# A change to a kernel

A Trainium2 kernel in raw Bass. Each change is traced through the code before it is run; then its result is given, and at the end why.

## The inputs

From the reference program:

~~~python
kernel_name = 'mk_seq_preln_d2_jaxref_r8_1499e8'
~~~

The reference program's inputs, by name, type and shape:

~~~text
L0_attn_hidden_states: float32 [4, 1024, 128]
L0_attn_wq: float32 [128, 128]
L0_attn_bq: float32 [128]
L0_attn_wk: float32 [128, 128]
L0_attn_bk: float32 [128]
L0_attn_wv: float32 [128, 128]
L0_attn_bv: float32 [128]
L0_attn_wo: float32 [128, 128]
L0_attn_bo: float32 [128]
L0_attn_wfq: float32 [128, 128]
L0_attn_bfq: float32 [128]
L0_attn_wfg: float32 [128, 128]
L0_attn_bfg: float32 [128]
L0_attn_up: float32 [16, 1, 8]
L0_attn_uz: float32 [16, 1, 8]
L0_ffn_gate_w: float32 [64, 128]
L0_ffn_gate_b: float32 [64]
L0_ffn_w1: float32 [64, 88, 128]
L0_ffn_w2: float32 [64, 128, 88]
L0_ffn_w3: float32 [64, 88, 128]
L0_ffn_ws1: float32 [176, 128]
L0_ffn_ws2: float32 [128, 176]
L0_ffn_ws3: float32 [176, 128]
L1_attn_ln1_g: float32 [128]
L1_attn_ln1_b: float32 [128]
L1_attn_wq: float32 [128, 128]
L1_attn_wk: float32 [128, 128]
L1_attn_wv: float32 [128, 128]
L1_attn_wo: float32 [128, 128]
L1_attn_bo: float32 [128]
L1_attn_ln2_g: float32 [128]
L1_attn_ln2_b: float32 [128]
L1_attn_w_ff1: float32 [128, 512]
L1_attn_b_ff1: float32 [512]
L1_attn_w_ff2: float32 [512, 128]
L1_attn_b_ff2: float32 [128]
L1_attn_w_d: float32 [128, 128]
L1_attn_b_d: float32 [128]
L1_ffn_router_w: float32 [8, 128]
L1_ffn_gate_w: float32 [8, 128, 256]
L1_ffn_gate_b: float32 [8, 256]
L1_ffn_up_w: float32 [8, 128, 256]
L1_ffn_up_b: float32 [8, 256]
L1_ffn_down_w: float32 [8, 256, 128]
L1_ffn_down_b: float32 [8, 128]
~~~

## The kernel

This version passes the check below. Parts that the changes do not touch are left out, as marked.

~~~python
from contextlib import ExitStack
import concourse.bass as bass
from concourse import mybir
F32 = mybir.dt.float32
F32R = mybir.dt.float32r
BF16 = mybir.dt.bfloat16
I32 = mybir.dt.int32
U32 = mybir.dt.uint32
ALU = mybir.AluOpType
ACT = mybir.ActivationFunctionType
X_AXIS = mybir.AxisListType.X
P = 128
D = 128
B, S = 4, 1024
NT = B * S // P
TB = S // P
# ... lines 17 to 21 left out
START = 1
# ... lines 23 to 25 left out
    def __init__(self, eng, sem, base=0, alone=False):
        self.eng, self.sem, self.base, self.alone, self.n = eng, sem, base, alone, 0
# ... lines 28 to 37 left out
def project_batches(nc, t, sem, ps):
    ctx = ExitStack()
    with ctx:
        def sb(name, shape, dt=F32):
            return ctx.enter_context(nc.sbuf_tensor(name, shape, dt))
# ... lines 43 to 48 left out
        stats = sb("stats", [P, TB, 6])
        mv = sb("mv", [P, TB, 2])
# ... lines 51 to 64 left out
        loaded, st_own, own, rst, trd, turned, xts, act, pe = (sem("p1_" + n) for n in (
# ... lines 66 to 121 left out
        def _(dve):
# ... lines 123 to 132 left out
            def normalise(b):
                dve.wait_ge(rst, b + 1)
                for i in range(TB):
                    last = dve.tensor_scalar(xn[:, i, :], X[:, b * TB + i, :], mv[:, i, 0:1],
                                             rstd[:, i:i + 1], ALU.subtract, ALU.mult)
                last.then_inc(trd, 1)
# ... lines 139 to 280 left out
def attend(nc, t, sem, ps):
    ctx = ExitStack()
    with ctx:
        def sb(name, shape, dt=F32):
            return ctx.enter_context(nc.sbuf_tensor(name, shape, dt))
        STEPS = 16
# ... lines 287 to 311 left out
        FIRST = sorted(halves(0, "Q", 0) + halves(0, "K", 0) + maxima(0.1, 0) + halves(8.2, "Q", 1, 1)
# ... lines 313 to 326 left out
        NF, NE = len(FIRST), len(batch_events(False))
# ... lines 328 to 381 left out
        def _(e):
            def turned(b, kind, u, c):
                return START + (b * NG + u) * 4 + (2 if kind == "K" else 0) + c + 1
            def event(b, ev, n):
# ... lines 386 to 407 left out
                else:
# ... lines 409 to 412 left out
                    src = {"Q": qrow, "K": krow, "M": mrow}[kind]
# ... lines 414 to 418 left out
            def score_step(b, n):
                g, hf, kt, pair = n // 32, n // 16 % 2, n // 2 % 8, n % 2
# ... lines 421 to 428 left out
            def values_step(b, k):
                g, hf, kt = k // STEPS, k // 8 % 2, k % 8
# ... lines 431 to 549 left out
E0, K0, CAP, I0 = 64, 6, 64, 88
SI = 2 * I0
# ... lines 552 to 559 left out
def normalise_chunk(dve, out, src, mv, c):
    for k in range(CH):
        tile = c * CH + k
        last = dve.tensor_scalar(out[:, k, :], src[:, tile, :], mv[:, 0, bass.ds(tile, 1)],
                                 mv[:, 1, bass.ds(tile, 1)], ALU.subtract, ALU.mult)
    return last
def finish_stats(dve, s, stats, mv, tmp, n):
# ... lines 567 to 569 left out
    s.done(dve.tensor_scalar(mv[:, 0, :], mv[:, 0, :], 0.5, None, ALU.mult))
# ... lines 571 to 573 left out
    s.do(dve.tensor_tensor(mv[:, 1, :], tmp[:, 0, :], tmp[:, 1, :], ALU.add))
STATS_STEPS = 7
def output_projection(nc, t, sem, ps):
    ctx = ExitStack()
    with ctx:
        def sb(name, shape, dt=F32):
            return ctx.enter_context(nc.sbuf_tensor(name, shape, dt))
        wo, bo = sb("wo0", [P, D]), sb("bo0", [P, D])
        ctile = sb("ctile", [P, 2, CH, D])
        cT = sb("ctxTt", [P, 2, CH * P])
        stats, tmp = sb("stats3", [P, NT, 6]), sb("tmp3", [P, 2, NT])
        X, att, mv = t["X"], t["att"], t["mv"]
        loaded, biased, taken, turned, turned_sb, proj, added, own, varr = (sem("p3_" + n) for n in (
            "loaded", "x_biased", "ctx_taken", "turned", "turned_copied", "projected", "added",
            "dve_steps", "var_ready"))
        block = ctx.enter_context(nc.Block())
        @block.sync
        def _(sp):
            for counter in (turned, added):
# ... lines 593 to 598 stand in the diff
            with pool.Fori(0, NC) as c:
                pool.tensor_tensor(X[:, bass.ds(c * CH, CH), :], X[:, bass.ds(c * CH, CH), :],
                                   bo[:].unsqueeze(1).broadcast_to([P, CH, D]), ALU.add).then_inc(biased, 1)
            pool.wait_ge(own, STATS_STEPS)
            pool.tensor_tensor(mv[:, 1, :], mv[:, 1, :], t["neg_half"][:, 0:NT], ALU.pow).then_inc(varr, 1)
            pool.wait_ge(varr, 1)
        @block.scalar
        def _(a):
            def take(c, i):
                a.activation(ctile[:, i, :, :], att[:, bass.ds(c * CH, CH), :], ACT.Copy).then_inc(taken, 1)
            def body(c, i, first, last):
# ... lines 610 to 613 left out
                a.activation(cT[:, i, :], ps[i][:], ACT.Copy).then_inc(turned_sb, 1)
# ... lines 615 to 617 left out
        def _(e):
            e.wait_ge(loaded, 32)
# ... lines 620 to 624 left out
            def body(c, i, first, last_chunk):
                if not last_chunk:
                    turn(c + 1, 1 - i)
                e.wait_ge(turned_sb, c + 1)
                if not first:
                    e.wait_ge(added, START + c - 1)
                for k in range(CH):
                    last = e.matmul(ps[2 + i][:, k * D:(k + 1) * D], cT[:, i, k * P:(k + 1) * P], wo[:],
# ... lines 633 to 637 left out
        def _(dve):
            def statistics(c):
                for k in range(CH):
                    dve.bn_stats(stats[:, c * CH + k, :], X[:, c * CH + k, :]).then_inc(t["stat_sem"], 1)
            def body(c, i, first, last):
                dve.wait_ge(proj, c + 1)
                dve.wait_ge(biased, c + 1)
                xc = X[:, bass.ds(c * CH, CH), :]
                dve.tensor_tensor(xc, xc, ps[2 + i][:].rearrange("p (k d) -> p k d", k=CH),
                                  ALU.add).then_inc(added, 1)
                if not first:
                    dve.wait_ge(added, START + c)
                    statistics(c - 1)
            chunks(dve, body)
            dve.wait_ge(added, START + NC)
# ... lines 653 to 667 stand in the diff
        sc = sb("gsc", [P, CH, E0])
        sel, rep, mask = sb("sel", [P, CH, E0]), sb("rep", [P, CH, E0]), sb("mask", [P, CH, E0])
        top = sb("top", [P, CH, 8])
        keyrow = sb("keyrow", [P, CH, E0])
        zero = sb("gzero", [P, E0])
# ... lines 673 to 680 stand in the diff
        rows = t["rows"].rearrange("(c k p) r -> c p k r", k=CH, p=P)
        DVE_STEPS = 9 + 3 * CH
        FIRST = 1
        @block.sync
# ... lines 685 to 694 stand in the diff
                    sp.wait_ge(own, FIRST + (c + 1) * DVE_STEPS)
                    sp.dma_start(rows[c], xrow[:, i, :, :]).then_inc(stored, 16)
            sp.wait_ge(stored, START + 16 * NC)
        @block.scalar
        def _(a):
            def exponentials(c, i):
                a.wait_ge(own, FIRST + c * DVE_STEPS + 2)
                a.activation(xrow[:, i, :, D:D + E0], sc[:], ACT.Exp).then_inc(ex, 1)
            def body(c, i, first, last):
                a.wait_ge(up, c + 1)
                a.wait_ge(hrd, START + c)
                a.activation(silu[:], t["bank23"][0:I0, :], ACT.Silu).then_inc(sil, 1)
                if not last:
                    exponentials(c + 1, 1 - i)
            exponentials(0, 0)
# ... lines 710 to 716 stand in the diff
                    last = e.transpose(ps[0][:, k * P:(k + 1) * P], xrow[:, i, k, 0:D], t["ident"][:])
                last.then_inc(turned, 1)
            def gate(c, i, first=False):
                e.wait_ge(turned_sb, c + 1)
                if not first:
                    e.wait_ge(own, FIRST + (c - 1) * DVE_STEPS + 2)
                    stand_alone(e)
                for k in range(CH):
                    last = e.matmul(ps[1][:, k * E0:(k + 1) * E0], xnT[:, i, k * P:(k + 1) * P], gw[:],
                                    start=True, stop=True)
                last.then_inc(gat, 1)
            def turn_keys(c):
                e.wait_ge(own, FIRST + (c + 1) * DVE_STEPS)
                e.wait_ge(t["keys_in"], START + c)
                stand_alone(e)
                for k in range(CH):
                    last = e.transpose(ps[7][0:E0, k * P:(k + 1) * P], keyrow[:, k, :], t["ident"][:])
                last.then_inc(kt, 1)
            def down_rows(c, i):
                e.wait_ge(hrd, START + c + 1)
                e.wait_ge(ysum, START + c)
# ... lines 738 to 742 left out
                last.then_inc(down, 1)
            def body(c, i, first, last_chunk):
                e.wait_ge(turned_sb, c + 1)
                e.wait_ge(hrd, START + c)
# ... lines 747 to 750 left out
                last.then_inc(up, 1)
# ... lines 752 to 765 left out
        def _(dve):
# ... lines 767 to 769 left out
            def normalise(c, i):
                normalise_chunk(dve, xrow[:, i, :, 0:D], X, mv, c).then_inc(norm, 1)
            def turned_rows(c, i):
                dve.wait_ge(turned, c + 1)
                dve.tensor_copy(xnT[:, i, :], ps[0][:]).then_inc(turned_sb, 1)
            def logits(c, i):
                s = Steps(dve, own, FIRST + c * DVE_STEPS, alone=True)
                dve.wait_ge(gat, c + 1)
# ... lines 778 to 780 left out
            def picks(c, i, first):
                s = Steps(dve, own, FIRST + c * DVE_STEPS + 2, alone=True)
                score = xrow[:, i, :, D:D + E0]
                dve.wait_ge(ex, c + 1)
# ... lines 785 to 800 left out
                if not first:
                    dve.wait_ge(kt, START + c)
                s.do(dve.tensor_tensor(keyrow[:], mask[:], bc(tokv[:, bass.ds(c * CH, CH)]), ALU.mult))
                assert s.n == DVE_STEPS - 2
            def hidden(c, i):
                dve.wait_ge(sil, c + 1)
                dve.tensor_tensor(hid[:, i, :], silu[:], t["bank45"][0:I0, :], ALU.mult).then_inc(hrd, 1)
            def finish(c):
                dve.wait_ge(kt, START + c + 1)
                dve.tensor_copy(keys[:, bass.ds(c * CH * P, CH * P)], ps[7][0:E0, :])\
                    .then_inc(t["keys_in"], 1)
                dve.wait_ge(down, c + 1)
                xc = X[:, bass.ds(c * CH, CH), :]
                dve.tensor_tensor(xc, xc, ps[6][:].rearrange("p (k d) -> p k d", k=CH),
                                  ALU.add).then_inc(ysum, 1)
            def body(c, i, first, last):
                if not last:
                    if not first:
                        dve.wait_ge(stored, START + 16 * c)
                    normalise(c + 1, 1 - i)
# ... lines 821 to 823 left out
                hidden(c, i)
                if not last:
                    logits(c + 1, 1 - i)
                if not first:
                    finish(c - 1)
# ... lines 829 to 835 stand in the diff
            dve.wait_ge(t["keys_in"], START + NC)
def pick_slots(nc, t, sem, ps):
    ctx = ExitStack()
    with ctx:
        def sb(name, shape, dt=F32):
            return ctx.enter_context(nc.sbuf_tensor(name, shape, dt))
# ... lines 842 to 844 left out
        first = sb("firstk", [P, CAP])
        both = sb("bothk", [E0, 2 * CAP])
        both2 = sb("bothk2", [E0, 2 * CAP])
        found = sb("found", [E0, CAP])
        keys, slotv = t["keys"], t["slotv"]
        own, turned = sem("p5_dve_steps"), sem("p5_turned")
        block = ctx.enter_context(nc.Block())
        @block.vector
        def _(dve):
            s = Steps(dve, own)
            s.done(dve.tensor_copy(fold[0:E0, :], keys[:, 0:half]))
            s.do(dve.tensor_copy(fold[E0:P, :], keys[:, half:N_TOK]))
# ... lines 857 to 874 left out
        def _(e):
            e.wait_ge(own, t["pick_steps"] - 5)
            e.transpose(ps[0][0:CAP, 0:E0], found[:], t["ident"][0:E0, 0:E0]).then_inc(turned, 1)
def routed_experts(nc, t, sem, ps):
    ctx = ExitStack()
    with ctx:
        def sb(name, shape, dt=F32):
            return ctx.enter_context(nc.sbuf_tensor(name, shape, dt))
        GT = 4
        NGR = E0 // 2 // GT
# ... lines 885 to 896 left out
        dst = sb("dstf", [P, NGR * GT])
        w13, wd = ([sem(f"p6_{n}_weights_{i}") for i in range(2)] for n in ("up", "down"))
        (ixr, dxr, gth, turned, turned_sb, up, sil, hrd, down, own, sct, freed, yrd) = (
            sem("p6_" + n) for n in (
                "index_ready", "target_ready", "gathered", "turned", "turned_copied", "up_done",
                "silu_done", "hidden_ready", "down_done", "dve_steps", "scattered", "scatter_over",
                "y_ready"))
# ... lines 904 to 915 left out
        def _(sp):
            for counter in (up, down, yrd, hrd, freed):
                sp.sem_inc(counter, START)
            def body(g, i, before, last, pair):
                if before >= 2:
                    sp.wait_ge(up, START + g - 1)
                sp.dma_start(w1[:, i, :], t["w1T"][:, bass.ds(g * EG * I0, EG * I0)]).then_inc(w13[i], 16)
                sp.dma_start(w3[:, i, :], t["w3T"][:, bass.ds(g * EG * I0, EG * I0)]).then_inc(w13[i], 16)
# ... lines 924 to 1009 left out
        def _(dve):
# ... lines 1011 to 1031 left out
            def turned_rows(g):
                dve.wait_ge(turned, g + 1)
                dve.tensor_copy(xT[:], ps[0][:]).then_inc(turned_sb, 1)
            def results(g, i):
                dve.wait_ge(freed, START + g)
                dve.wait_ge(down, START + g + 1)
# ... lines 1038 to 1040 left out
            def body(g, i, before, last, pair):
                dve.wait_ge(sil, g + 1)
                dve.tensor_tensor(hid[:, i, :], silu[:], ps[2][0:I0, :], ALU.mult).then_inc(hrd, 1)
# ... lines 1044 to 1054 left out
FF = 4 * D
E1, F1 = 8, 256
KSCALE = DH1 ** -0.25
def rstd_of(pool, t, own, steps, ready):
    pool.wait_ge(own, steps)
    pool.tensor_tensor(t["mv"][:, 1, :], t["mv"][:, 1, :], t["neg_half"][:, 0:NT], ALU.pow).then_inc(ready, 1)
def expert_weights(nc, t, sb, sem):
    NF = F1 // P
# ... lines 1063 to 1066 left out
    w["loaded"], w["split_high"], w["split"] = (sem("w7_" + n) for n in ("loaded", "high_parts", "low_parts"))
    def load(sp):
        for dst, n in (("gate7", "gate_w1"), ("up7", "up_w1")):
            sp.dma_start(w[dst][:], t[n].rearrange("e d f -> d e f")).then_inc(w["loaded"], 16)
        sp.dma_start(w["down7"][:].rearrange("p e n d -> p (e n) d"),
                     t["down_w1"].rearrange("e (n p) d -> p (e n) d", p=P)).then_inc(w["loaded"], 16)
    def split(pool):
        pool.wait_ge(w["loaded"], 48)
# ... lines 1075 to 1083 left out
def combine(nc, t, sem, ps):
    ctx = ExitStack()
    with ctx:
        def sb(name, shape, dt=F32):
            return ctx.enter_context(nc.sbuf_tensor(name, shape, dt))
        YB = 4
        yk = sb("yk", [P, YB, CH, K0 * D])
        ysum = sb("ysumt", [P, 2, CH, D])
        stats, tmp = sb("stats7", [P, NT, 6]), sb("tmp7", [P, 2, NT])
        X, XO, mv = t["X"], t["XO"], t["mv"]
        ld = [sem(f"p7_rows_loaded_{i}") for i in range(YB)]
        summed, added, stat, own, var1, nrm = (sem("p7_" + n) for n in (
            "summed", "added", "stats", "dve_steps", "rstd_ready", "normed"))
# ... lines 1097 to 1099 left out
        def _(sp):
            sp.sem_inc(summed, START)
            def load(c, i):
                sp.dma_start(yk[:, i, :, :], y[c]).then_inc(ld[i], 16)
            for c in range(YB):
                load(c, c)
            with sp.Fori(1, NC // YB) as c4:
                for i in range(YB):
# ... lines 1108 to 1113 stand in the diff
            rstd_of(pool, t, own, STATS_STEPS, var1)
            rstd_of(pool, t, own, 2 * STATS_STEPS, var1)
            pool.wait_ge(var1, 2)
        @block.vector
        def _(dve):
            def statistics(src, c, done):
                for k in range(CH):
                    dve.bn_stats(stats[:, c * CH + k, :], src[:, c * CH + k, :]).then_inc(done, 1)
            def add(c, i, count, first=False):
                dve.wait_ge(ld[i], count)
                for k in range(CH):
                    last = dve.reduce_sum(ysum[:, i % 2, k, :], yk[:, i, k, :].rearrange("p (s d) -> p d s", s=K0),
                                          X_AXIS)
                last.then_inc(summed, 1)
                if not first:
                    dve.wait_ge(added, c)
                    statistics(X, c - 1, stat)
                dve.wait_ge(summed, START + c + 1)
                xc = X[:, bass.ds(c * CH, CH), :]
                dve.tensor_tensor(xc, xc, ysum[:, i % 2, :, :], ALU.add).then_inc(added, 1)
# ... lines 1134 to 1138 left out
            dve.wait_ge(added, NC)
            statistics(X, NC - 1, stat)
            dve.wait_ge(stat, NT)
            finish_stats(dve, Steps(dve, own), stats, mv, tmp, NT)
            dve.wait_ge(var1, 1)
            def normalise(c):
                normalise_chunk(dve, XO[:, bass.ds(c * CH, CH), :], X, mv, c).then_inc(nrm, 1)
            normalise(0)
            with dve.Fori(1, NC) as c:
                normalise(c)
                dve.wait_ge(nrm, c)
                statistics(XO, c - 1, stat)
            dve.wait_ge(nrm, NC)
# ... lines 1152 to 1157 stand in the diff
        def sb(name, shape, dt=F32):
            return ctx.enter_context(nc.sbuf_tensor(name, shape, dt))
# ... lines 1160 to 1168 stand in the diff
        ktok, vtok = sb("ktok", [P, TB, D]), sb("vtok", [P, NT, D])
        qs, qe, qn = sb("qs", [P, CH, D]), sb("qe", [P, CH, D]), sb("qn", [P, CH, D])
        qT = sb("q1T", [P, N_TOK])
        qm, qd = sb("qm", [P, CH * H1]), sb("qd", [P, CH * H1])
        km, ksum, krec = sb("km", [P, 2]), sb("ksum", [P, 1]), sb("krec", [P, 1])
        cmat = sb("cmat", [P, D])
# ... lines 1175 to 1182 stand in the diff
            "projected"))
        h_copied, k_copied, v_copied, q_exp, q_copied, k_exp, e_copied, a_copied = (
            sem("p8_" + n) for n in ("h_copied", "k_copied", "v_copied", "q_exp_done", "q_copied",
                                     "k_exp_done", "exp_k_copied", "a_copied"))
        block = ctx.enter_context(nc.Block())
        Q_STEPS, K_STEPS = 5, 4
        def batches(eng, body):
            body(0, True, False)
            with eng.Fori(1, B - 1) as b:
                body(b, False, False)
            body(B - 1, False, True)
        @block.sync
# ... lines 1195 to 1207 stand in the diff
            pool.wait_ge(ld, LOADED)
            with pool.Fori(0, B) as b:
                pool.wait_ge(nrm, (b + 1) * CB)
                xc = XO[:, bass.ds(b * TB, TB), :]
                pool.tensor_tensor(xc, xc, bo[:].unsqueeze(1).broadcast_to([P, TB, D]), ALU.add)\
                    .then_inc(biased, 1)
            rstd_of(pool, t, own2, STATS_STEPS, rst)
            pool.wait_ge(rst, 1)
        @block.tensor
        def _(e):
            e.wait_ge(ld, LOADED)
            def turn(c, i):
                e.wait_ge(nrm, c + 1)
# ... lines 1221 to 1223 left out
            def project(c, i):
                e.wait_ge(h_copied, c + 1)
                e.wait_ge(k_copied, START + c)
                e.matmul(ps[1][:], wk[:], hT[:, i, :], start=True, stop=True).then_inc(kmm, 1)
# ... lines 1228 to 1232 left out
            def turn_q(c):
                e.wait_ge(q_own, (c + 1) * Q_STEPS)
# ... lines 1235 to 1239 left out
            def turn_k(b):
                e.wait_ge(k_exp, b + 1)
                e.wait_ge(added, START + b * CB)
# ... lines 1243 to 1253 left out
            def apply(b):
                e.wait_ge(k_own, (b + 1) * K_STEPS)
# ... lines 1256 to 1289 left out
        def _(a):
            a.wait_ge(ld, LOADED)
            def copy_h(c, i):
                a.wait_ge(turned, c + 1)
                a.activation(hT[:, i, :], ps[0][:], ACT.Identity, bias=lncol[:, 1:2],
                             scale=lncol[:, 0:1]).then_inc(h_copied, 1)
# ... lines 1296 to 1343 left out
        def _(dve):
            dve.wait_ge(ld, LOADED)
            def normalise(c, i):
                normalise_chunk(dve, h[:, i, :, :], XO, mv, c).then_inc(nrm, 1)
# ... lines 1348 to 1383 left out
            def add(b):
                dve.wait_ge(projected, b + 1)
                dve.wait_ge(biased, b + 1)
                for c in range(CB):
                    xc = XO[:, bass.ds(b * TB + c * CH, CH), :]
                    dve.tensor_tensor(xc, xc, ps[6 + c][:].rearrange("p (k d) -> p k d", k=CH),
                                      ALU.add).then_inc(added, 1)
                dve.wait_ge(added, START + (b + 1) * CB)
                for k in range(TB):
                    dve.bn_stats(stats[:, b * TB + k, :], XO[:, b * TB + k, :]).then_inc(stat, 1)
            def body(b, first, last):
# ... lines 1395 to 1397 left out
                if not last:
                    dve.wait_ge(turned, b * CB + 1)
                    normalise(b * CB + 2, 0)
# ... lines 1401 to 1404 left out
                if not last:
                    dve.wait_ge(turned, b * CB + 2)
                    normalise(b * CB + 3, 1)
# ... lines 1408 to 1410 left out
            normalise(0, 0)
            normalise(1, 1)
            batches(dve, body)
            maxima_k(B - 1)
            context(B - 1)
# ... lines 1416 to 1439 stand in the diff
        @block.sync
# ... lines 1441 to 1455 stand in the diff
            def rstd(c):
                v = mv[:, 1, bass.ds(c * CH, CH)]
                pool.wait_ge(own, (c + 1) * STATS_STEPS)
                pool.tensor_tensor(v, v, t["neg_half"][:, 0:CH], ALU.pow).then_inc(rst, 1)
            def body(c, i, first, last):
                cs = bass.ds(c * CH, CH)
                pool.wait_ge(ysum, START + c)
                pool.tensor_tensor(yb[:, i, :, :], XO[:, cs, :],
                                   bf2[:].unsqueeze(1).broadcast_to([P, CH, D]), ALU.add).then_inc(yb_r, 1)
                pool.tensor_tensor(X[:, cs, :], X[:, cs, :],
                                   bd[:].unsqueeze(1).broadcast_to([P, CH, D]), ALU.add).then_inc(xb_r, 1)
# ... lines 1467 to 1471 left out
            pool.wait_ge(rst, NC)
        @block.tensor
        def _(e):
            e.wait_ge(ld, LOADED)
            def turn(c, i):
                e.wait_ge(nrm, c + 1)
# ... lines 1478 to 1480 left out
            def back(c, i, between=None):
                e.wait_ge(gl, START + (c + 1) * NF)
                e.wait_ge(ysum, START + c)
# ... lines 1484 to 1487 left out
                last.then_inc(f2, 1)
                if between:
                    between()
                e.wait_ge(ysum, START + c + 1)
                e.wait_ge(yts, START + c)
                for k in range(CH):
                    last = e.transpose(ps[6][:, k * P:(k + 1) * P], y[:, k, :], t["ident"][:])
                last.then_inc(yturned, 1)
                e.wait_ge(yts, START + c + 1)
                e.wait_ge(xs, START + c)
# ... lines 1498 to 1500 left out
                last.then_inc(d1, 1)
            def body(c, i, first, last):
                e.wait_ge(hts, c + 1)
                for n in range(NF):
                    if not first:
                        e.wait_ge(gl, START + (c - 1) * NF + n + 1)
                    e.matmul(ps[1 + n][:], wf1[:, n * P:(n + 1) * P], hT[:, i, :], start=True,
                             stop=True).then_inc(f1, 1)
# ... lines 1509 to 1518 left out
        def _(a):
            a.wait_ge(ld, LOADED)
            def turned_rows(c, i):
                a.wait_ge(turned, START + c + 1)
                a.activation(hT[:, i, :], ps[0][:], ACT.Identity, bias=lncol[:, 1:2],
                             scale=lncol[:, 0:1]).then_inc(hts, 1)
            def turned_sums(c):
                a.wait_ge(yturned, START + c + 1)
                a.activation(yT[:], ps[6][:], ACT.Copy).then_inc(yts, 1)
            def body(c, i, first, last):
                if not first:
                    a.wait_ge(f2, START + c - 1)
                for n in range(NF):
                    a.wait_ge(f1, c * NF + n + 1)
                    a.activation(f[:, i, n, :], ps[1 + n][:], ACT.Gelu_apprx_tanh,
                                 bias=bf1[:, n:n + 1]).then_inc(gl, 1)
                if not last:
                    turned_rows(c + 1, 1 - i)
                if not first:
                    turned_sums(c - 1)
                if last:
                    turned_sums(c)
            turned_rows(0, 0)
            chunks(a, body)
        @block.vector
        def _(dve):
            def normalise(c, i):
                dve.wait_ge(turned, START + c - 1)
                normalise_chunk(dve, h[:, i, :, :], XO, mv, c).then_inc(nrm, 1)
            def back(c, i):
                dve.wait_ge(f2, START + c + 1)
                dve.wait_ge(yb_r, c + 1)
                dve.wait_ge(yturned, START + c)
                dve.tensor_tensor(y[:], ps[5][:].rearrange("p (k d) -> p k d", k=CH), yb[:, i, :, :],
                                  ALU.add).then_inc(ysum, 1)
                dve.wait_ge(d1, c + 1)
                dve.wait_ge(xb_r, c + 1)
                xc = X[:, bass.ds(c * CH, CH), :]
                dve.tensor_tensor(xc, xc, ps[7][:].rearrange("p (k d) -> p k d", k=CH),
                                  ALU.add).then_inc(xs, 1)
                dve.wait_ge(xs, START + c + 1)
                for k in range(CH):
                    dve.bn_stats(stats[:, c * CH + k, :], X[:, c * CH + k, :]).then_inc(stat, 1)
                dve.wait_ge(stat, (c + 1) * CH)
                cs = bass.ds(c * CH, CH)
                finish_stats(dve, Steps(dve, own, c * STATS_STEPS, alone=True), stats[:, cs, :],
                             mv[:, :, cs], tmp, CH)
            def body(c, i, first, last):
                if not last:
                    normalise(c + 1, 1 - i)
                if not first:
                    back(c - 1, 1 - i)
                if last:
# ... lines 1572 to 1577 stand in the diff
        def sb(name, shape, dt=F32):
            return ctx.enter_context(nc.sbuf_tensor(name, shape, dt))
        NF = F1 // P
# ... lines 1581 to 1589 stand in the diff
        prob, mx, pw = sb("prob7", [P, CH, E1]), sb("mx7", [P, CH]), sb("pw7", [P, 2, CH, E1])
        pT = sb("pT7", [E1, CH * P])
        sil = sb("sil7", [P, 2, CH * P])
# ... lines 1593 to 1601 stand in the diff
        DVE_STEPS = 12 + 2 * CH
        UN = E1 * NF
        ADDS = E1 * CH
        out = t["out"].rearrange("b (n k p) d -> (b n) p k d", k=CH, p=P)
        @block.sync
# ... lines 1607 to 1623 stand in the diff
            def turn(c, i):
                e.wait_ge(nrm, c + 1)
                e.wait_ge(ini, START + c)
                for k in range(CH):
                    last = e.transpose(ps[0][:, k * P:(k + 1) * P], xf[:, k, :], t["ident"][:])
                last.then_inc(turned, 1)
            def router(c, i):
                e.wait_ge(xts, 2 * c + 1)
                for k in range(CH):
                    last = e.matmul(ps[1][:, k * E1:(k + 1) * E1], xT[:, k * P:(k + 1) * P], rw[:],
                                    start=True, stop=True)
                last.then_inc(rt, 1)
            def turn_weights(c, i):
                e.wait_ge(own, (c + 1) * DVE_STEPS)
                stand_alone(e)
                for k in range(CH):
                    last = e.transpose(ps[6][0:E1, k * P:(k + 1) * P], pw[:, i, k, :], t["ident"][:])
                last.then_inc(pt, 1)
            def bias(c, i):
                e.wait_ge(ptr, c + 1)
                e.wait_ge(xts, 2 * c + 2)
# ... lines 1645 to 1647 left out
                last.then_inc(db, 1)
            def down(c, x):
                e.wait_ge(hd, START + c * UN + (x + 1) * NF)
                e.wait_ge(ac, START + c * ADDS + x * CH)
# ... lines 1652 to 1655 left out
                last.then_inc(dn, 1)
            def body(c, i, first, last_chunk):
                for x in range(E1):
                    for n in range(NF):
                        u = x * NF + n
                        if u == 0:
                            e.wait_ge(xls, c + 1)
                        e.wait_ge(hd, START + c * UN + max(u - 1, 0))
# ... lines 1664 to 1668 left out
                        m.then_inc(gu, 1)
# ... lines 1670 to 1692 left out
        def _(a):
            a.wait_ge(ld, LOADED)
            def turned_rows(c, i):
                a.wait_ge(turned, START + c + 1)
                a.wait_ge(rt, START + c)
                a.activation(xT[:], ps[0][:], ACT.Copy).then_inc(xts, 1)
                a.activation(xh[:, i, :], ps[0][:], ACT.Copy).then_inc(xts, 1)
            def exponentials(c):
                a.wait_ge(own, c * DVE_STEPS + 2)
                a.activation(prob[:], sc[:], ACT.Exp).then_inc(ex, 1)
            def body(c, i, first, last_chunk):
                for u in range(UN):
                    a.wait_ge(gu, c * UN + u + 1)
                    a.wait_ge(hd, START + c * UN + max(u - 1, 0))
                    a.activation(sil[:, u % 2, :], ps[2 + 2 * (u % 2)][:], ACT.Silu,
                                 bias=bg[:, u // NF, u % NF:u % NF + 1]).then_inc(sl, 1)
# ... lines 1709 to 1717 left out
        @block.vector
        def _(dve):
            dve.wait_ge(ld, LOADED)
            def bc(ap):
                return ap.unsqueeze(2).broadcast_to([P, CH, E1])
            def route(c, i, u, first=False):
                at = {1: 0, 4: 0, 6: 0, 9: 2, 10: 5, 11: 5 + CH, 12: 7 + CH, 13: 8 + 2 * CH}
                s = Steps(dve, own, c * DVE_STEPS + at.get(u, 0), alone=True)
                if u == 1:
                    dve.wait_ge(turned, START + c)
                    normalise_chunk(dve, xf, X, mv, c).then_inc(nrm, 1)
                elif u == 4:
                    dve.wait_ge(xts, 2 * c + 2)
                    dve.tensor_tensor(xl[:, i, :], xT[:], xh[:, i, :].bitcast(F32), ALU.subtract)\
                        .then_inc(xls, 1)
                elif u == 6:
                    dve.wait_ge(rt, START + c + 1)
                    lg = ps[1][:, 0:CH * E1].rearrange("p (k e) -> p k e", k=CH)
                    s.do(dve.reduce_max(mx[:], lg, X_AXIS))
                    s.do(dve.tensor_tensor(sc[:], lg, bc(mx[:]), ALU.subtract))
                elif u == 9:
                    dve.wait_ge(ex, c + 1)
# ... lines 1740 to 1759 left out
                elif u == 14:
                    dve.wait_ge(pt, c + 1)
                    dve.tensor_copy(pT[:], ps[6][0:E1, :]).then_inc(ptr, 1)
                elif u == 15:
                    dve.wait_ge(db, c + 1)
                    if not first:
                        dve.wait_ge(st, START + 16 * (c - 1))
                    dve.tensor_tensor(acc[:, i, :, :], X[:, bass.ds(c * CH, CH), :],
                                      ps[0][:].rearrange("p (k d) -> p k d", k=CH),
                                      ALU.add).then_inc(ini, 1)
            def add_expert(c, i, x):
                dve.wait_ge(dn, c * E1 + x + 1)
                for k in range(CH):
                    if x:
                        dve.wait_ge(ac, START + c * ADDS + (x - 1) * CH + k + 1)
                    else:
                        dve.wait_ge(ini, START + c + 1)
                    dve.scalar_tensor_tensor(out=acc[:, i, k, :], in0=ps[7][:, k * D:(k + 1) * D],
                                             scalar=pw[:, i, k, x:x + 1], in1=acc[:, i, k, :],
                                             op0=ALU.mult, op1=ALU.add).then_inc(ac, 1)
            def body(c, i, first, last_chunk):
                for x in range(E1):
                    for n in range(NF):
                        u = x * NF + n
                        dve.wait_ge(sl, c * UN + u + 1)
                        dve.scalar_tensor_tensor(out=hid[:, x % 2, n, :], in0=ps[3 + 2 * (u % 2)][:],
                                                 scalar=bu[:, x, n:n + 1], in1=sil[:, u % 2, :],
                                                 op0=ALU.add, op1=ALU.mult).then_inc(hd, 1)
# ... lines 1788 to 1801 left out
def network(nc, t):
    with ExitStack() as ctx:
        def sb(name, shape, dt=F32, c=ctx):
            return c.enter_context(nc.sbuf_tensor(name, shape, dt))
        def sem(name):
            return ctx.enter_context(nc.semaphore(name))
# ... lines 1808 to 1814 left out
        t["X"] = sb("X", [P, NT, D])
        t["mv"] = sb("mv_all", [P, 2, NT])
        t["neg_half"] = sb("neg_half", [P, NT])
# ... lines 1818 to 1820 left out
        with nc.Block() as block:
            @block.sync
            def _(sp):
                sp.dma_start(ident[:], t["ident"]).then_inc(consts, 16)
                sp.wait_ge(consts, 16)
            @block.gpsimd
# ... lines 1827 to 1832 stand in the diff
            with ExitStack() as c2:
                t["gco"] = sb("gco", [P, NT, 2, H0], F32, c2)
                attention_buffers(t, lambda n, shape, dt=F32: sb(n, shape, dt, c2), sem)
                project_batches(nc, t, sem, ps)
                attend(nc, t, sem, ps)
            output_projection(nc, t, sem, ps)
        with ExitStack() as c:
            for n, dt in (("slotv", F32), ("tok", F32), ("full", F32), ("gidx", I32)):
                t[n] = sb(n, [P, E0 // 2], dt, c)
            with ExitStack() as c2:
                t["keys"] = sb("keys", [E0, N_TOK], F32, c2)
                gate_and_shared(nc, t, sem, ps)
                pick_slots(nc, t, sem, ps)
# ... lines 1846 to 1851 stand in the diff
        experts_of_two(nc, t, sem, ps)
def constants(np):
    u = np.arange(S, dtype=np.float64) - S // 2
    u2_low = np.mod(u * u, 128)
    one = np.ones(S)
    krows = np.stack([u * u - u2_low, u2_low, u * u - u2_low, u2_low, u, u, -one, -one], -1)
    part = np.arange(P)
    return {
# ... lines 1860 to 1862 left out
        "block32": (part[:, None] // DH1 == part[None] // DH1).astype(np.float32),
        "tokv": (N_TOK - P * np.arange(NT)[None] - part[:, None]).astype(np.float32),
    }
def kernel(**inputs):
# ... lines 1867 to 1869 left out
    a = {k: np.asarray(v) for k, v in inputs.items()}
    l0, f0, l1, f1 = ({k[len(p):]: v for k, v in a.items() if k.startswith(p)}
# ... lines 1872 to 1901 left out
~~~

## The check

Each version is built for the chip and then run in the instruction-level simulator with its race detector on. The run must end, and the outputs must be finite and agree with the reference within bounds. A version can fail by a data race, a semaphore race, a deadlock, NaN or inf, wrong values, a read of memory that it has not written, or a refusal by the build. The simulator fills memory that was never written with NaN and refuses most reads of bytes that still belong to an earlier tile.

## Change 1, to the kernel above

~~~diff
--- before.py
+++ after.py
@@ -593,6 +593,7 @@
                 sp.sem_inc(counter, START)
             sp.dma_start(wo[:], t["wo"]).then_inc(loaded, 16)
             sp.dma_start(bo[:], t["bo"].partition_broadcast(P)).then_inc(loaded, 16)
+            load_weights(sp, t["w4"])
         @block.gpsimd
         def _(pool):
             pool.wait_ge(loaded, 32)
@@ -653,15 +654,25 @@
             statistics(NC - 1)
             dve.wait_ge(t["stat_sem"], NT)
             finish_stats(dve, Steps(dve, own), stats, mv, tmp, NT)
+def load_weights(sp, w):
+    for dst, src in w["transfers"]:
+        sp.dma_start(dst, src).then_inc(w["loaded"], 16)
+def gate_weights(t, sb, sem):
+    shapes = {"gw": [P, E0], "gb": [P, E0], "ws1": [P, SI], "ws3": [P, SI], "ws2": [I0, 2, D], "tokv": [P, NT]}
+    w = {n: sb(n, shape) for n, shape in shapes.items()}
+    w["loaded"] = sem("p4_loaded")
+    w["transfers"] = [(w["gw"][:], t["gate_wT"]), (w["ws1"][:], t["ws1T"]), (w["ws3"][:], t["ws3T"]),
+                      (w["ws2"][:], t["ws2T"]), (w["tokv"][:], t["tokv"]),
+                      (w["gb"][:], t["gate_b0"].partition_broadcast(P))]
+    return w
 def gate_and_shared(nc, t, sem, ps):
     ctx = ExitStack()
     with ctx:
         def sb(name, shape, dt=F32):
             return ctx.enter_context(nc.sbuf_tensor(name, shape, dt))
-        gw, gb = sb("gw", [P, E0]), sb("gb", [P, E0])
-        ws1, ws3 = sb("ws1", [P, SI]), sb("ws3", [P, SI])
-        ws2 = sb("ws2", [I0, 2, D])
-        tokv = sb("tokv", [P, NT])
+        gw, gb, ws1, ws3, ws2, tokv, loaded = (t["w4"][n] for n in ("gw", "gb", "ws1", "ws3", "ws2", "tokv",
+                                                                    "loaded"))
+        LOADED = 16 * len(t["w4"]["transfers"])
         xrow = sb("xrow", [P, 2, CH, ROW])
         xnT = sb("xnT", [P, 2, CH * P])
         mx, den = sb("gmx", [P, 2, CH]), sb("gden", [P, 2, CH])
@@ -673,8 +684,8 @@
         silu = sb("silu", [I0, 2 * CH * P])
         hid = sb("hid", [I0, 2, 2 * CH * P])
         X, mv, keys = t["X"], t["mv"], t["keys"]
-        (loaded, norm, turned, turned_sb, up, sil, hrd, down, gat, ex, own, kt, stored, ysum) = (
-            sem("p4_" + n) for n in ("loaded", "x_normed", "turned", "turned_copied", "up_done", "silu_done",
+        (norm, turned, turned_sb, up, sil, hrd, down, gat, ex, own, kt, stored, ysum) = (
+            sem("p4_" + n) for n in ("x_normed", "turned", "turned_copied", "up_done", "silu_done",
                                      "hidden_ready", "down_done", "gate_done", "exp_done", "dve_steps",
                                      "keys_turned", "rows_stored", "z_added"))
         block = ctx.enter_context(nc.Block())
@@ -685,10 +696,6 @@
         def _(sp):
             for counter in (stored, hrd, ysum, kt, t["keys_in"]):
                 sp.sem_inc(counter, START)
-            for dst, src in ((gw[:], "gate_wT"), (ws1[:], "ws1T"), (ws3[:], "ws3T"), (ws2[:], "ws2T"),
-                             (tokv[:], "tokv")):
-                sp.dma_start(dst, t[src]).then_inc(loaded, 16)
-            sp.dma_start(gb[:], t["gate_b0"].partition_broadcast(P)).then_inc(loaded, 16)
             with sp.Fori(0, NC // 2) as c2:
                 for i in range(2):
                     c = 2 * c2 + i
@@ -710,7 +717,7 @@
             chunks(a, body)
         @block.tensor
         def _(e):
-            e.wait_ge(loaded, 16 * 6)
+            e.wait_ge(loaded, LOADED)
             def turn(c, i):
                 e.wait_ge(norm, c + 1)
                 for k in range(CH):
@@ -829,7 +836,7 @@
                 if last:
                     finish(c)
             normalise(0, 0)
-            dve.wait_ge(loaded, 16 * 6)
+            dve.wait_ge(loaded, LOADED)
             turned_rows(0, 0)
             logits(0, 0)
             chunks(dve, body)
@@ -1108,6 +1115,7 @@
                     c = YB * c4 + i
                     sp.wait_ge(summed, START + c - YB + 1)
                     load(c, i)
+            load_weights(sp, t["w8"])
             t["w7"]["load"](sp)
         @block.gpsimd
         def _(pool):
@@ -1152,6 +1160,16 @@
             statistics(XO, NC - 1, stat)
             dve.wait_ge(stat, 2 * NT)
             finish_stats(dve, Steps(dve, own, STATS_STEPS), stats, mv, tmp, NT)
+def linear_weights(t, sb, sem):
+    shapes = {"wk": [P, D], "wqv": [P, 2 * D], "wo": [P, D], "bo": [P, D], "block32": [P, D], "ln": [P, 2]}
+    w = {n: sb("l1_" + n, shape) for n, shape in shapes.items()}
+    w["loaded"] = sem("p8_loaded")
+    col = lambda v: v.rearrange("(p a) -> p a", a=1)
+    w["transfers"] = [(w["wk"][:], t["l1_wk"]), (w["wqv"][:, 0:D], t["l1_wq"]),
+                      (w["wqv"][:, D:2 * D], t["l1_wv"]), (w["wo"][:], t["l1_wo"]),
+                      (w["block32"][:], t["block32"]), (w["bo"][:], t["l1_bo"].partition_broadcast(P)),
+                      (w["ln"][:, 0:1], col(t["ln1_g"])), (w["ln"][:, 1:2], col(t["ln1_b"]))]
+    return w
 def linear_attention(nc, t, sem, ps):
     ctx = ExitStack()
     with ctx:
@@ -1160,9 +1178,9 @@
         CB = TB // CH
         assert CB == 2
         W = CH * P
-        wk, wqv, wo, bo = sb("wk1", [P, D]), sb("wqv1", [P, 2 * D]), sb("wo1", [P, D]), sb("bo1", [P, D])
-        lncol = sb("ln1col", [P, 2])
-        block32 = sb("block32", [P, D])
+        wk, wqv, wo, bo, lncol, block32, ld = (t["w8"][n] for n in ("wk", "wqv", "wo", "bo", "ln", "block32",
+                                                                    "loaded"))
+        LOADED = 16 * len(t["w8"]["transfers"])
         h = sb("h1", [P, 2, CH, D])
         hT = sb("h1T", [P, 2, W])
         kT, ke = sb("k1T", [P, N_TOK]), sb("k1e", [P, S])
@@ -1175,8 +1193,8 @@
         aT = sb("a1T", [P, S])
         stats, tmp = sb("stats8", [P, NT, 6]), sb("tmp8", [P, 2, NT])
         XO, mv = t["XO"], t["mv"]
-        ld, nrm, biased, stat, rst, own2, q_own, k_own, added = (sem("p8_" + n) for n in (
-            "loaded", "normed", "xo_biased", "stats", "rstd_ready", "stat_steps", "q_steps", "k_steps",
+        nrm, biased, stat, rst, own2, q_own, k_own, added = (sem("p8_" + n) for n in (
+            "normed", "xo_biased", "stats", "rstd_ready", "stat_steps", "q_steps", "k_steps",
             "added"))
         turned, kmm, qvm, q_turned, e_turned, ctx_done, applied, projected = (sem("p8_" + n) for n in (
             "turned", "k_done", "qv_done", "q_turned", "exp_k_turned", "context_done", "applied",
@@ -1195,13 +1213,7 @@
         def _(sp):
             for counter in (k_copied, v_copied, q_copied, added):
                 sp.sem_inc(counter, START)
-            for dst, n in ((wk[:], "l1_wk"), (wqv[:, 0:D], "l1_wq"), (wqv[:, D:2 * D], "l1_wv"),
-                           (wo[:], "l1_wo"), (block32[:], "block32")):
-                sp.dma_start(dst, t[n]).then_inc(ld, 16)
-            sp.dma_start(bo[:], t["l1_bo"].partition_broadcast(P)).then_inc(ld, 16)
-            for i, n in enumerate(("ln1_g", "ln1_b")):
-                sp.dma_start(lncol[:, i:i + 1], t[n].rearrange("(p a) -> p a", a=1)).then_inc(ld, 16)
-        LOADED = 16 * 8
+            load_weights(sp, t["w9"])
         @block.gpsimd
         def _(pool):
             t["w7"]["do_split"](pool)
@@ -1416,24 +1428,37 @@
             add(B - 1)
             dve.wait_ge(stat, NT)
             finish_stats(dve, Steps(dve, own2), stats, mv, tmp, NT)
+def feed_forward_weights(t, sb, sem):
+    NF = FF // P
+    shapes = {"wf1": [P, FF], "wf2": [P, NF, D], "wd": [P, D], "ln": [P, 2], "bf1": [P, NF], "bf2": [P, D],
+              "bd": [P, D]}
+    w = {n: sb("ff_" + n, shape) for n, shape in shapes.items()}
+    w["loaded"] = sem("p9_loaded")
+    col = lambda v: v.rearrange("(p a) -> p a", a=1)
+    w["transfers"] = [(w["wf1"][:], t["w_ff1"]), (w["wd"][:], t["w_d"]),
+                      (w["wf2"][:], t["w_ff2"].rearrange("(f p) d -> p f d", p=P)), (w["bf1"][:], t["b_ff1"]),
+                      (w["bf2"][:], t["b_ff2"].partition_broadcast(P)),
+                      (w["bd"][:], t["b_d"].partition_broadcast(P)),
+                      (w["ln"][:, 0:1], col(t["ln2_g"])), (w["ln"][:, 1:2], col(t["ln2_b"]))]
+    return w
 def feed_forward(nc, t, sem, ps):
     ctx = ExitStack()
     with ctx:
         def sb(name, shape, dt=F32):
             return ctx.enter_context(nc.sbuf_tensor(name, shape, dt))
         NF = FF // P
-        wf1, wf2, wd = sb("wf1", [P, FF]), sb("wf2", [P, NF, D]), sb("wd", [P, D])
-        lncol, bf1 = sb("ln2col", [P, 2]), sb("bf1", [P, NF])
-        bf2, bd = sb("bf2", [P, D]), sb("bd", [P, D])
+        wf1, wf2, wd, lncol, bf1, bf2, bd, ld = (t["w9"][n] for n in ("wf1", "wf2", "wd", "ln", "bf1", "bf2",
+                                                                      "bd", "loaded"))
+        LOADED = 16 * len(t["w9"]["transfers"])
         h, hT = sb("h2", [P, 2, CH, D]), sb("h2T", [P, 2, CH * P])
         f = sb("f2", [P, 2, NF, CH * P])
         y, yT = sb("y2", [P, CH, D]), sb("y2T", [P, CH * P])
         yb = sb("yb2", [P, 2, CH, D])
         stats, tmp = sb("stats9", [P, NT, 6]), sb("tmp9", [P, 2, CH])
         X, XO, mv = t["X"], t["XO"], t["mv"]
-        ld, nrm, turned, hts, f1, gl, f2, ysum, yturned, yts, d1, xs, stat, own, rst, yb_r, xb_r = (
+        nrm, turned, hts, f1, gl, f2, ysum, yturned, yts, d1, xs, stat, own, rst, yb_r, xb_r = (
             sem("p9_" + n) for n in (
-                "loaded", "normed", "turned", "turned_copied", "ff1_done", "gelu_done", "ff2_done",
+                "normed", "turned", "turned_copied", "ff1_done", "gelu_done", "ff2_done",
                 "y_summed", "y_turned", "y_copied", "wd_done", "x_added", "stats", "dve_steps",
                 "rstd_ready", "y_biased", "x_biased"))
         block = ctx.enter_context(nc.Block())
@@ -1441,15 +1466,7 @@
         def _(sp):
             for counter in (ysum, yts, xs, gl, f2, turned, yturned):
                 sp.sem_inc(counter, START)
-            for dst, n in ((wf1[:], "w_ff1"), (wd[:], "w_d")):
-                sp.dma_start(dst, t[n]).then_inc(ld, 16)
-            sp.dma_start(wf2[:], t["w_ff2"].rearrange("(f p) d -> p f d", p=P)).then_inc(ld, 16)
-            sp.dma_start(bf1[:], t["b_ff1"]).then_inc(ld, 16)
-            sp.dma_start(bf2[:], t["b_ff2"].partition_broadcast(P)).then_inc(ld, 16)
-            sp.dma_start(bd[:], t["b_d"].partition_broadcast(P)).then_inc(ld, 16)
-            for i, n in enumerate(("ln2_g", "ln2_b")):
-                sp.dma_start(lncol[:, i:i + 1], t[n].rearrange("(p a) -> p a", a=1)).then_inc(ld, 16)
-        LOADED = 16 * 8
+            load_weights(sp, t["w10"])
         @block.gpsimd
         def _(pool):
             pool.wait_ge(ld, LOADED)
@@ -1572,6 +1589,14 @@
                     back(c, i)
             normalise_chunk(dve, h[:, 0, :, :], XO, mv, 0).then_inc(nrm, 1)
             chunks(dve, body)
+def router_weights(t, sb, sem):
+    NF = F1 // P
+    shapes = {"rw": [P, E1], "bg": [P, E1, NF], "bu": [P, E1, NF], "bdn": [E1, D]}
+    w = {n: sb("moe_" + n, shape) for n, shape in shapes.items()}
+    w["loaded"] = sem("p10_loaded")
+    w["transfers"] = [(w["rw"][:], t["router_wT"]), (w["bdn"][:], t["down_b1"])]\
+        + [(w[n][:].rearrange("p e n -> p (e n)"), t[src]) for n, src in (("bg", "gate_b1"), ("bu", "up_b1"))]
+    return w
 def experts_of_two(nc, t, sem, ps):
     ctx = ExitStack()
     with ctx:
@@ -1581,9 +1606,8 @@
         w = t["w7"]
         wdn = w["down7"]
         gate, upw = ([w[n + "_high"], w[n + "_low"]] for n in ("gate7", "up7"))
-        rw = sb("rw", [P, E1])
-        bg, bu = sb("bg7", [P, E1, NF]), sb("bu7", [P, E1, NF])
-        bdn = sb("bdn7", [E1, D])
+        rw, bg, bu, bdn, ld = (t["w10"][n] for n in ("rw", "bg", "bu", "bdn", "loaded"))
+        LOADED = 16 * len(t["w10"]["transfers"])
         xf, xT = sb("xf7", [P, CH, D]), sb("xf7T", [P, CH * P])
         xh, xl = sb("xf7h", [P, 2, CH * P], F32R), sb("xf7l", [P, 2, CH * P], F32R)
         sc, rep, top = sb("sc7", [P, CH, E1]), sb("rep7", [P, CH, E1]), sb("top7", [P, CH, 8])
@@ -1593,9 +1617,9 @@
         hid = sb("hid7", [P, 2, NF, CH * P])
         acc = sb("acc7", [P, 2, CH, D])
         X, mv = t["X"], t["mv"]
-        ld, nrm, turned, xts, xls, own, ex, rt, pt, ptr, db, ini, gu, sl, hd, dn, ac, st = (
+        nrm, turned, xts, xls, own, ex, rt, pt, ptr, db, ini, gu, sl, hd, dn, ac, st = (
             sem("p10_" + n) for n in (
-                "loaded", "normed", "turned", "turned_copied", "low_ready", "dve_steps", "exp_done", "routed",
+                "normed", "turned", "turned_copied", "low_ready", "dve_steps", "exp_done", "routed",
                 "p_turned", "p_copied", "bias_done", "acc_begun", "gate_up_done", "silu_done",
                 "hidden_ready", "down_done", "accumulated", "stored"))
         block = ctx.enter_context(nc.Block())
@@ -1607,17 +1631,12 @@
         def _(sp):
             for counter in (hd, turned, st, ac, ini, rt):
                 sp.sem_inc(counter, START)
-            sp.dma_start(rw[:], t["router_wT"]).then_inc(ld, 16)
-            for dst, n in ((bg, "gate_b1"), (bu, "up_b1")):
-                sp.dma_start(dst[:].rearrange("p e n -> p (e n)"), t[n]).then_inc(ld, 16)
-            sp.dma_start(bdn[:], t["down_b1"]).then_inc(ld, 16)
             with sp.Fori(0, NC // 2) as c2:
                 for i in range(2):
                     c = 2 * c2 + i
                     sp.wait_ge(ac, START + (c + 1) * ADDS)
                     sp.dma_start(out[c], acc[:, i, :, :]).then_inc(st, 16)
             sp.wait_ge(st, START + 16 * NC)
-        LOADED = 16 * 4
         @block.tensor
         def _(e):
             e.wait_ge(ld, LOADED)
@@ -1827,6 +1846,7 @@
             def _(pool):
                 pool.memset(t["neg_half"][:], -0.5)
         t["ident"] = ident
+        t["w4"] = gate_weights(t, sb, sem)
         with ExitStack() as c:
             t["qkv"] = sb("qkv", [P, NT, 3 * D], F32, c)
             t["att"] = t["qkv"][:, :, 0:D]
@@ -1846,6 +1866,8 @@
             routed_experts(nc, t, sem, ps)
         t["XO"] = sb("XO", [P, NT, D])
         t["w7"] = expert_weights(nc, t, sb, sem)
+        t["w8"], t["w9"], t["w10"] = (weights(t, sb, sem) for weights in (
+            linear_weights, feed_forward_weights, router_weights))
         combine(nc, t, sem, ps)
         linear_attention(nc, t, sem, ps)
         feed_forward(nc, t, sem, ps)
~~~

### Trace

1. The diff, hunk by hunk.
 - output_projection sync: `load_weights(sp, t["w4"])` after the wo and bo loads.
 - New `load_weights` and `gate_weights`. Buffers gw, gb, ws1, ws3, ws2, tokv; semaphore `p4_loaded`; six transfers.
 - gate_and_shared: takes seven values from `t["w4"]`, drops "loaded" from its semaphore list, drops its own loads, and PE and DVE wait for `LOADED`.
 - combine sync: `load_weights(sp, t["w8"])` before the w7 load.
 - `linear_weights`: wk, wqv, wo, bo, block32, ln, `p8_loaded`. linear_attention uses them and its sync issues w9.
 - `feed_forward_weights`: wf1, wf2, wd, ln, bf1, bf2, bd, `p9_loaded`. feed_forward uses them and issues w10.
 - `router_weights`: rw, bg, bu, bdn, `p10_loaded`. experts_of_two uses them without loading.
 - network: w4 allocated before scope `c`; w8, w9, w10 allocated after w7.

2. Do the tuple unpackings match?
 - Gate operands: seven targets, seven names, in the same order. Linear: wk, wqv, wo, bo, lncol, block32, ld against "wk", "wqv", "wo", "bo", "ln", "block32", "loaded", seven each. Feed forward: eight and eight, with "ln" at lncol. Router: five and five.
 - Semaphores: the gate list has 13 targets (norm to ysum) and 13 names ("x_normed" to "z_added"). Linear's first list has 8 and 8. Feed forward has 16 and 16. Experts has 17 and 17. Each drops its first element on both sides, so no name shifts.

3. Does each wait equal what is incremented?
 - w4: gw, ws1, ws3, ws2, tokv, gb make six transfers, 96, equal to the old `16 * 6`.
 - w8: wk, two halves of wqv, wo, block32, bo, two ln columns make eight, 128, as before.
 - w9: wf1, wd, wf2, bf1, bf2, bd, two ln columns make eight, 128.
 - w10: rw, bdn, bg, bu make four, 64, as before.
 Each wait asks for the whole total, so partial arrivals of several DMAs on one semaphore cannot satisfy it early. The page "DMA: Bandwidth & Descriptors" says only the full increment shows landed data, and the full total needs all of them.

4. Is every load issued exactly once before its waiter?
 - w4: SP in output_projection, outside any loop; that function is called before gate_and_shared.
 - w8: SP in combine, after the `sp.Fori(1, NC // YB)` loop, since its indentation matches the `with`. One issue only.
 - w9: SP in linear_attention, right after the START increments. w10: SP in feed_forward, likewise.
 - The order in network is combine, linear_attention, feed_forward, experts_of_two. No waiter precedes its producer, and no issuing SP waits on the new semaphores. The w8 issue stands behind `sp.wait_ge(summed, START + c - YB + 1)`, which DVE meets as it did before. No cycle appears.

5. Does a late transfer outlive its block and hit reused memory? SP in output_projection issues six DMAs that nobody in that block awaits. Their destinations come from `gate_weights(t, sb, sem)` with network's `sb`, whose default is `c=ctx`, so they live until network ends. Scope `c` with qkv and gco is opened later and closed without touching them. The same holds for w8 to w10, allocated in ctx after the scope `c` of the routed phase is closed. No later tensor can land on those bytes, whenever the DMA finishes.

6. Can the w8, w9, w10 destinations overlap something still being read? They take space once used by the attention phase's buffers. The first writer is w8 in combine, and combine's own `yk` loads start in freed space on the same basis. The w9 and w10 writes come one and two blocks later still, into tensors that no intervening function names. Stores from earlier phases matter too: gate_and_shared ends with `sp.wait_ge(stored, START + 16 * NC)`. The closing waits of routed_experts are left out (924 to 1009), but SP's first DMA into ctx space in combine comes after that block, and the w8 issue comes later than the `yk` loads.

7. Are the readers behind the waits? Gate: PE starts with `e.wait_ge(loaded, LOADED)`; gw, ws1, ws3 and ws2 are its operands. DVE executes `normalise(0, 0)`, which reads X and mv only, then waits before `logits(0, 0)`; gb and tokv are read in picks, later. Linear: Pool waits `ld` before bo, PE at its start, ACT before lncol, DVE at its start; block32 sits behind one of these. Feed forward: Pool, PE and ACT wait before bf2, bd, wf1 and bf1. DVE in feed_forward has no printed `ld` wait, and its printed operands (h, XO, mv, y, yb, X) include no loaded weight. Experts: PE, ACT and DVE all begin with the wait.

8. Does `LOADED` exist where closures use it? It was defined after the sync block and is now defined at the top of each function, earlier than every user. In linear_attention `NF` is not involved. In feed_forward_weights NF = 512/128 = 4, in router_weights NF = 2, the same as in their users. Shapes such as wf2 [128, 4, 128] and bg [128, 8, 2] rearranged to 16 columns are unchanged.

9. Legality and semaphores. All transfers are fp32 to fp32 from SP, with no cast or transpose, so HWDGE takes them. `sem` enters network's ctx in both versions, so the four "loaded" semaphores were already kept to the end and the total does not grow. Their allocation only moves earlier. No START is added to them, nor was one before.

10. Name clashes: new tensor names "l1_wk" and "l1_wo" equal DRAM keys. The passing code allocated SBUF "tokv" and "block32" beside DRAM keys of those names, which suggests names are tolerated, but the DRAM declarations are left out. This stays a small risk.

11. Space. w4 is 256+256+704+704+1024+128 = 3072 bytes, now also live in projection, attention and the routed phase. w8 is 3080, w9 5656, w10 672. In linear_attention the printed tensors are about 77 KB, X and XO 32 KB, w7 about 57 KB if its unseen shapes are seven of 8192, and the new ones 12.5 KB with w4: about 180 KB of roughly 208 KiB. In combine `yk` is 49152 with CH = 4, and the sum is lower. Attention and routed_experts cannot be totalled since their tensors are left out; growth there is 3 KiB.

12. Weighing. No missing wait, miscount or memory reuse was found. The riskiest new access is the w4 load left in flight at the end of output_projection, and it is closed by `e.wait_ge(loaded, LOADED)` and `dve.wait_ge(loaded, LOADED)` together with the ctx lifetime. What remains is a refusal for space in the attention phase, 3 KiB larger. The forecast is that the version should pass.

Verdict before the run: it passes the check (chance of passing: 86 in 100).

### Result

The version failed with a semaphore race.

~~~text
SemaphoreRace: PE (I-11950) increments semaphore 212:p9_turned from 1 to 2 and is not ordered after DVE (I-12261)'s wait for it >= 1, which can be met by SP (I-11860) (incremented it to 1) and also by this update: on hardware the wait may pass after either.
~~~

## Trying a fix

DVE (I-12261) runs `normalise(1, ...)`: `dve.wait_ge(turned, START + c - 1)` asks for 1, which SP's START (I-11860) supplies. PE (I-11950), likely in the first `turn`, raises it from 1 to 2. PE needs only `nrm`, not that DVE wait. Formerly the `ld` transfers were issued after SP's START increments, so PE's `ld` wait ordered PE after them; `load_weights(sp, t["w9"])` in the previous block removed that order. ACT's `f2` wait at c=1 against PE's first `f2` increment has the same shape. The repair must order `ld` waiters after START. Listing the loaded semaphore last among the counters, with `LOADED` one higher, does so without a new semaphore. All four blocks lost this edge, so each gets it.

~~~diff
--- before.py
+++ after.py
@@ -673,5 +673,5 @@
         gw, gb, ws1, ws3, ws2, tokv, loaded = (t["w4"][n] for n in ("gw", "gb", "ws1", "ws3", "ws2", "tokv",
                                                                     "loaded"))
-        LOADED = 16 * len(t["w4"]["transfers"])
+        LOADED = START + 16 * len(t["w4"]["transfers"])
         xrow = sb("xrow", [P, 2, CH, ROW])
         xnT = sb("xnT", [P, 2, CH * P])
@@ -695,5 +695,5 @@
         @block.sync
         def _(sp):
-            for counter in (stored, hrd, ysum, kt, t["keys_in"]):
+            for counter in (stored, hrd, ysum, kt, t["keys_in"], loaded):
                 sp.sem_inc(counter, START)
             with sp.Fori(0, NC // 2) as c2:
@@ -1181,5 +1181,5 @@
         wk, wqv, wo, bo, lncol, block32, ld = (t["w8"][n] for n in ("wk", "wqv", "wo", "bo", "ln", "block32",
                                                                     "loaded"))
-        LOADED = 16 * len(t["w8"]["transfers"])
+        LOADED = START + 16 * len(t["w8"]["transfers"])
         h = sb("h1", [P, 2, CH, D])
         hT = sb("h1T", [P, 2, W])
@@ -1212,5 +1212,5 @@
         @block.sync
         def _(sp):
-            for counter in (k_copied, v_copied, q_copied, added):
+            for counter in (k_copied, v_copied, q_copied, added, ld):
                 sp.sem_inc(counter, START)
             load_weights(sp, t["w9"])
@@ -1450,5 +1450,5 @@
         wf1, wf2, wd, lncol, bf1, bf2, bd, ld = (t["w9"][n] for n in ("wf1", "wf2", "wd", "ln", "bf1", "bf2",
                                                                       "bd", "loaded"))
-        LOADED = 16 * len(t["w9"]["transfers"])
+        LOADED = START + 16 * len(t["w9"]["transfers"])
         h, hT = sb("h2", [P, 2, CH, D]), sb("h2T", [P, 2, CH * P])
         f = sb("f2", [P, 2, NF, CH * P])
@@ -1465,5 +1465,5 @@
         @block.sync
         def _(sp):
-            for counter in (ysum, yts, xs, gl, f2, turned, yturned):
+            for counter in (ysum, yts, xs, gl, f2, turned, yturned, ld):
                 sp.sem_inc(counter, START)
             load_weights(sp, t["w10"])
@@ -1608,5 +1608,5 @@
         gate, upw = ([w[n + "_high"], w[n + "_low"]] for n in ("gate7", "up7"))
         rw, bg, bu, bdn, ld = (t["w10"][n] for n in ("rw", "bg", "bu", "bdn", "loaded"))
-        LOADED = 16 * len(t["w10"]["transfers"])
+        LOADED = START + 16 * len(t["w10"]["transfers"])
         xf, xT = sb("xf7", [P, CH, D]), sb("xf7T", [P, CH * P])
         xh, xl = sb("xf7h", [P, 2, CH * P], F32R), sb("xf7l", [P, 2, CH * P], F32R)
@@ -1630,5 +1630,5 @@
         @block.sync
         def _(sp):
-            for counter in (hd, turned, st, ac, ini, rt):
+            for counter in (hd, turned, st, ac, ini, rt, ld):
                 sp.sem_inc(counter, START)
             with sp.Fori(0, NC // 2) as c2:
~~~

The new totals are 97, 129, 129 and 65, and each needs every transfer plus SP's last increment. PE's `turned` and `f2` updates are then ordered after the START they follow. No space or semaphore is added. The risks are a left-out wait on a literal count and a refusal to mix SP and transfer increments, though `stored` already mixes them. A later hidden fault is possible; passing is likely. Chance of passing: 88 in 100.

The patched version passed the check.

The run confirms that ordering the `ld` waiters after START cures the message's race; a chip run was not made. "ACT's `f2` wait at c=1" is no second instance: PE's `hts` wait follows ACT's `turned` wait for 2, which needs SP's increment, made after `f2`'s. The lines of `turn` and PE's calls of `turn` and `back` are left out, so this reading and the try's rest on a guess at them. "The repair must order `ld` waiters after START" was too strict: by the rule, ordering PE's first `turned` increment after SP's, or after DVE's wait, is enough. The three other blocks' hunks are unproven, and each block's `loaded` or `ld` waiters lose their overlap with SP's START increments.

## Why change 1 failed

The rule for a wait for at least a count is this: an increment that could also meet the wait in place of one that it counted must be ordered after the wait, or after the increments that the wait counted. The first try names the order that gave the second before the change.

By the code a chip would lose nothing here. The first wait protects nothing, since `h[:, 1]` has no earlier reader in the block, and without SP's 1 a later threshold would need more PE turns, not fewer.

The trace in hindsight. Step 4 asked only whether each load is issued once and before its waiters, and whether a cycle exists. Step 9 closed semaphores with "No START is added to them", meaning the loaded semaphores. No step asked what the removed loads ordered, though step 4 placed w9 in linear_attention, one block early. Setting `for counter in (ysum, yts, xs, gl, f2, turned, yturned)` beside DVE's `turned` wait at c = 1 and PE's `e.wait_ge(nrm, c + 1)` at c = 0 would have shown two possible suppliers of the 1.

Step 12 then left only "a refusal for space in the attention phase" as a risk, which was false: the patched version adds no space and passes. Step 6 also leaned on `yk` using freed space "on the same basis", which is no closing line. The tuple counts, the transfer totals and the byte sums of the four weight groups recount correctly.

To carry over. When loads are hoisted out of a block whose issuing engine first raises start counters, check every wait that counts a start increment, those of the first trips above all. The old wait on the loads may have been all that ordered another engine's increment after the starting one; an increment ordered after the wait itself does not need that order.
